# A change to a kernel

A Trainium2 kernel in raw Bass. Each change is traced through the code before it is run; then its result is given, and at the end why.

## The inputs

From the reference program:

~~~python
kernel_name = 'mk_prb_d1_jaxref_r8_0bf9f9'
~~~

The reference program's inputs, by name, type and shape:

~~~text
L0_attn_hidden_states: float32 [2, 1024, 512]
L0_attn_W_in: float32 [2048, 512]
L0_attn_conv_w: float32 [1024, 4]
L0_attn_conv_b: float32 [1024]
L0_attn_Wx: float32 [64, 1024]
L0_attn_dt_ln_w: float32 [32]
L0_attn_b_ln_w: float32 [16]
L0_attn_c_ln_w: float32 [16]
L0_attn_Wdt: float32 [1024, 32]
L0_attn_dt_bias: float32 [1024]
L0_attn_A: float32 [1024, 16]
L0_attn_D_param: float32 [1024]
L0_attn_W_out: float32 [512, 1024]
L0_ffn_qweight_gu: uint32 [64, 2752]
L0_ffn_qzeros_gu: uint32 [4, 344]
L0_ffn_scales_gu: float32 [4, 2752]
L0_ffn_g_idx_gu: int32 [512]
L0_ffn_qweight_down: uint32 [172, 512]
L0_ffn_qzeros_down: uint32 [10, 64]
L0_ffn_scales_down: float32 [10, 512]
L0_ffn_g_idx_down: int32 [1376]
~~~

## The kernel

This version passes the check below. Parts that the changes do not touch are left out, as marked.

~~~python
from contextlib import ExitStack
import concourse.bass as bass
from concourse import mybir
ALU = mybir.AluOpType
ACT = mybir.ActivationFunctionType
F32 = mybir.dt.float32
F32R = mybir.dt.float32r
U32 = mybir.dt.uint32
I32 = mybir.dt.int32
P = 128
T = 512
HID = 512
KT = HID // P
D = 1024
NC = D // P
N = 16
R = 32
XP = R + 2 * N
TAPS = 4
HALO = TAPS - 1
F = 1376
NF = -(-F // P)
# ... lines 23 to 27 left out
PAIR = 2
SPC = N // PAIR
STEPS = NC * SPC
FIRST = 0
NA, NBR = 4, 3
NDA, NHB = 4, 4
NGATE = 4
NCV = 3
# ... lines 36 to 52 stand in the diff
def at(steps, s):
# ... lines 54 to 91 stand in the diff
UNIT |= {("g", j): 3 * NC + 2 * j for j in range(NF)}
UNIT |= {("up", j): 3 * NC + 2 * j + 1 for j in range(NF)}
UNIT |= {("down", j): 3 * NC + 2 * NF + j for j in range(NF)}
UNITS = len(UNIT)
# ... lines 96 to 98 left out
def build(nc, x, W_in, conv_w, conv_b, Wx, dt_ln_w, b_ln_w, c_ln_w, Wdt, dt_bias, A, D_param, W_out,
          qw_gu, qz_gu, sc_gu, idx_gu, qw_d, qz_d, sc_d, idx_d, consts, out):
    tokens = x.shape[0] * x.shape[1]
# ... lines 102 to 108 stand in the diff
    with ctx:
        def sb(name, shape, dt=F32):
# ... lines 111 to 118 left out
        ring_a = sb("ring_a", [P, NA, 2, T], F32R)
        ring_b = sb("ring_b", [P, NBR, 2, T], F32R)
# ... lines 121 to 125 left out
        gate = sb("gate", [P, NGATE, T])
        ffn_e = sb("ffn_e", [P, T])
        ffn_g = sb("ffn_g", [P, T])
        ffn_u = sb("ffn_u", [P, T])
        h_hl = sb("h_hl", [P, 2, T], F32R)
# ... lines 131 to 150 left out
        shift = sb("shift", [P, 1], U32)
# ... lines 152 to 162 left out
        ps = ctx.enter_context(nc.psum_tensor("ps", [P, 8, T], F32))
        acc = ps[:, 0:4, :]
        PB = [ps[:, 4, :], ps[:, 5, :]]
# ... lines 166 to 175 left out
        stored = [sem(f"stored{k}") for k in range(4)]
        a_full = [sem(f"a_full{k}") for k in range(NA)]
        b_full = [sem(f"b_full{k}") for k in range(NBR)]
        wx_done = sem("wx_done")
        p_full = sem("p_full"); p_read = [sem("p_read0"), sem("p_read1")]
# ... lines 181 to 184 left out
        bc_stored = sem("bc_stored")
# ... lines 186 to 188 left out
        gate_ready = sem("gate_ready")
        h_ready = sem("h_ready"); hh_ready = sem("hh_ready"); hl_ready = sem("hl_ready")
        down_done = sem("down_done")
# ... lines 192 to 196 left out
        tok_full = [sem("tok_full0"), sem("tok_full1")]
        res_done = sem("res_done"); out_evac = sem("out_evac")
        tok_out = [sem("tok_out0"), sem("tok_out1")]
# ... lines 200 to 202 left out
        def chunk_no(i, c):
            return NC * i + (NC + c + 1)
        def added_no(i, s):
            return sum(PREADD) * i + sum(PREADD[k] if k >= 0 else 0 for k in range(s + 1)) if s >= 0 else (
                sum(PREADD) * i - sum(PREADD[k] for k in range(STEPS + s + 1, STEPS)))
        def limit(base, m):
            return cst[:, base:base + 1] if m is FIRST else cst[:, bass.ds(m + base, 1)]
# ... lines 210 to 238 stand in the diff
        wout_nat = bc_all[:, WORDS:WORDS + HID // P * D].rearrange("p (f d) -> p f d", f=HID // P)
        dword_tiles = [u, wout_nat[:, 0:HID // P, 0:HID]]
        dwords = [dword_tiles[j // NC][:, j % NC, :].bitcast(U32) for j in range(NF)]
# ... lines 242 to 260 left out
        STAGES = len(stage)
# ... lines 262 to 264 left out
        res_tile, out_tile = [conv[:, 2, :], e_cg[:]], [conv[:, 0, :], conv[:, 1, :]]
        DEQ = 3 * NC
        def unit_view(tile, n):
            kind, k = KIND[n]
            if kind in ("g", "up") and width(k) < P:
                return tile.rearrange("p a (k f) -> p a k f", k=KT)[:, :, :, 0:width(k)]
            if kind == "down":
                return tile[0:width(k)]
# ... lines 273 to 291 stand in the diff
                for tile, lo, hi in ((dword_tiles[0], 0, NC), (dword_tiles[1], NC, full)):
                    sp.dma_start(tile[r:P:8, 0:hi - lo, :].bitcast(U32),
                                 qw_d[P // 8 * lo:P // 8 * hi, :].rearrange("(j w) f -> w j f", w=P // 8)
# ... lines 295 to 303 stand in the diff
        @block.sync
        def _(sp):
            def load_x(m, block_no):
                for t in range(KT):
                    sp.dma_start(lnx[t], x_tok[block_no, t]).then_inc(ln_full, 16)
# ... lines 309 to 314 left out
            for n in range(UNITS):
                if n == NC:
# ... lines 317 to 319 left out
                    for r in range(8):
                        sp.dma_start(words[r:P:8, :, :],
                                     qw_gu.rearrange("(k w) f -> w k f", k=KT)).then_inc(words_full, 16)
                if n == DEQ + 1:
                    sp.wait_ge(prep_mm, DEQ)
                    load_down_words(sp)
                sp.wait_ge(prep_lo, n + 1)
# ... lines 327 to 380 stand in the diff
                for k, (a, b) in enumerate(((0, 0), (0, 1), (1, 0))):
                    last = nc.tensor.matmul(psum, stat(a), mov(b), start=start and k == 0, stop=stop and k == 2,
# ... lines 383 to 392 left out
            for n in range(UNITS):
# ... lines 394 to 409 left out
                for f in range(KT):
# ... lines 411 to 415 left out
                    elif kind in ("g", "up"):
                        col = (kind == "up") * F + k * P
                        rows = pick[:, f * P:(f + 1) * P]
# ... lines 419 to 422 left out
                if kind == "down":
                    rows = dpick[:, k * P:k * P + w]
                    nc.tensor.matmul(ps[0:w, n % 4, :], rows, dsc_parts, start=True, stop=True)
                    last = nc.tensor.matmul(ps[0:w, 4 + n % 4, :], rows, dz_rows, start=True, stop=True)
                last.then_inc(prep_mm, 1)
            pe.wait_ge(prep_lo, UNITS)
# ... lines 429 to 442 stand in the diff
                                  lambda b: xT[:, b, f, :], f == 0, f == KT - 1)
                last.then_inc(p_full, 1)
            def into_acc(ring, slot, rows, hl, last_of_block, done):
                for t in range(KT):
                    last = parts3(acc[:, t, :], lambda a: hl[0:rows, a, t * P:(t + 1) * P],
                                  lambda b: ring[0:rows, slot, b, :], False, last_of_block)
                last.then_inc(done, 1)
            def transposes(i, t):
                kind = ("xt", t)
                bank, _, _ = psum_use(i, kind)
                psum_free(pe, i, kind)
                for f in range(KT):
                    last = nc.tensor.transpose(PB[bank][:, f * P:(f + 1) * P], lnx[t][:, f * P:(f + 1) * P], ident)
                last.then_inc(p_full, 1)
            def x_project(m, c):
# ... lines 458 to 464 left out
            def mean_squares(i, m):
                bank, _, _ = psum_use(i, ("ms", 0))
                psum_free(pe, i, ("ms", 0))
                pe.wait_ge(sq_ready, m + 1)
                nc.tensor.matmul(PB[bank], mean_m[0:XP, :], sp_l[0:XP, 0, :], start=True, stop=True,
                                 skip_group_check=True).then_inc(p_full, 1)
            def delta_rows(i, c, m):
                bank, _, _ = psum_use(i, ("dtz", c))
                psum_free(pe, i, ("dtz", c))
                if m is not None:
# ... lines 475 to 493 stand in the diff
                    pe.wait_ge(pair_added, added_no(i, s))
                else:
                    pe.wait_ge(p_done, step_no(i, s))
                if g == 0:
                    pe.wait_ge(y_added, chunk_no(i, c - 1))
                pairs = 1 if PREADD[s] else PAIR
                for k in range(pairs):
# ... lines 501 to 516 stand in the diff
                for t in at(RES_STEP, s):
                    if t == 0:
                        pe.wait_ge(out_evac, KT * i + KT)
                    pe.wait_ge(tok_full[t % 2], 16 * (2 * i + (t // 2 + 1)))
# ... lines 521 to 551 stand in the diff
                for s in range(HEAD, STEPS):
                    step(i, s)
# ... lines 554 to 556 left out
        def _(act):
            links = [0, 0, 0]
            def link(ins, i):
                links[i is not None] += 1
                ins.then_inc(act_link, 1)
                n = links[i is not None]
                act.wait_ge(act_link, n if i is None else ACT_LINKS * i + (links[0] + n))
# ... lines 564 to 604 left out
            def x_high(i, t):
                bank, full, _ = psum_use(i, ("xt", t))
                act.wait_ge(p_full, full)
                nc.scalar.copy(xT[:, 0, :, t * P:(t + 1) * P],
                               PB[bank].rearrange("p (k t) -> p k t", k=KT)).then_inc(xh_ready, 1)
# ... lines 610 to 617 left out
            def u_tanh(m, c):
                act.wait_ge(cv_ready, NC * m + (c + 1))
                if m is not FIRST or c >= 1:
                    act.wait_ge(u_ready, NC * m + c)
                nc.scalar.activation(e_cg[:], conv[:, c % NCV, :], ACT.Tanh).then_inc(ue_ready, 1)
            def squares(m):
                act.wait_ge(wx_done, m + 1)
                if m is not FIRST:
                    act.wait_ge(delta_ready, NC // 2 * m)
                nc.scalar.activation(sp_l[0:XP, 0, :], M[0:XP, :], ACT.Square).then_inc(sq_ready, 1)
            def root_mean(i, m):
                bank, full, _ = psum_use(i, ("ms", 0))
                act.wait_ge(p_full, full)
                nc.scalar.activation(sp_l[0:XP, 0, :], PB[bank][0:XP, :], ACT.Sqrt,
                                     bias=eps_rms[0:XP, :]).then_inc(p_read[bank], 1)
            def store_bc(m):
                act.wait_ge(xdn_ready, m + 1)
                act.dma_start(bc_dram, xdn[R:XP, :]).then_inc(bc_stored, 16)
            def softplus(i, q, pairs, chunks):
# ... lines 637 to 645 left out
                for c in (2 * q, 2 * q + 1):
                    bank, _, read = psum_use(i, ("dtz", c))
# ... lines 648 to 650 left out
            def skip(i, c):
                act.wait_ge(yl_ready, chunk_no(i, c - 2))
                act.wait_ge(u_ready, NC * i + (c + 1))
                nc.scalar.activation(ud[:, c % 2, :], u[:, c % NC, :], ACT.Copy,
                                     scale=dpar[:, c % NC:c % NC + 1]).then_inc(ud_ready, 1)
            def y_high(i, c):
# ... lines 657 to 676 stand in the diff
                              ).then_inc(full[g], 16)
            def rows(i, g):
                act.wait_ge(dbu_done, step_no(i, g - SPC))
                broadcast(i, 0, B_bc, g, bb_full)
                act.wait_ge(p_done, step_no(i, g - SPC))
                broadcast(i, N, C_bc, g, cb_full)
            def rows_leave(i, ts):
                for t in ts:
                    if t == 0:
                        act.wait_ge(u_ready, NC * i + NC)
                        act.wait_ge(wout_done, chunk_no(i, -1))
                    if t >= 2:
                        act.wait_ge(tok_out[t % 2], 32 * i)
# ... lines 690 to 695 stand in the diff
                    rows(i, s + 2)
                if g == 0:
                    act.wait_ge(delta_ready, NC // 2 * i + (c // 2 + 1))
                act.wait_ge(nsum_done, step_no(i, s - NDA))
                for k in range(PAIR):
                    last = nc.scalar.activation(dA[:, s % NDA, k, :], delta[:, c % 4, :], ACT.Exp,
                                                scale=A_sb[:, c, g * PAIR + k:g * PAIR + k + 1])
# ... lines 703 to 732 stand in the diff
                    y_high(i, c - 1)
                if not first:
# ... lines 735 to 760 stand in the diff
            with act.Fori(0, BLOCKS) as i:
                links[1] = 0
# ... lines 763 to 772 left out
        def _(pool):
# ... lines 774 to 780 left out
            for n in range(DEQ, UNITS):
                pool.wait_ge(prep_hi, n + 1)
                nc.gpsimd.tensor_tensor(unit_view(stage[n % STAGES][:, 1:2, :], n),
                                        unit_view(w_deq[n % 2].rearrange("p (a t) -> p a t", a=1), n),
                                        unit_view(stage[n % STAGES][:, 0:1, :], n).bitcast(F32),
                                        ALU.subtract).then_inc(prep_lo, 1)
            pool.sem_inc(dbu_done, STEPS)
            pool.sem_inc(yl_ready, NC)
            def y_low(i, c):
# ... lines 790 to 795 stand in the diff
                    nc.gpsimd.tensor_tensor(dA[:, s % NDA, 0, :], dA[:, s % NDA, 0, :], dA[:, s % NDA, 1, :],
                                            ALU.add).then_inc(pair_added, 1)
            def step(i, s, first=False):
# ... lines 799 to 804 left out
                nc.gpsimd.tensor_tensor(hb[:, s % NHB, :, :], B_bc[:, g * PAIR:(g + 1) * PAIR, :],
                                        du[:, c % 2, :].unsqueeze(1).broadcast_to([P, PAIR, T]),
# ... lines 807 to 821 stand in the diff
                for s in range(HEAD, STEPS):
                    step(i, s)
# ... lines 824 to 826 left out
        def _(dve):
            links = [0, 0]
            def link(ins, i=None):
                links[i is not None] += 1
                ins.then_inc(vec_link, 1)
                n = links[i is not None]
                dve.wait_ge(vec_link, n if i is None else VEC_LINKS * i + (links[0] + n))
# ... lines 834 to 916 left out
            dve.sem_inc(scan_done, STEPS)
            dve.sem_inc(p_done, STEPS)
            dve.sem_inc(y_added, NC)
            dve.sem_inc(y_gated, NC)
# ... lines 921 to 927 stand in the diff
                                        xT[:, 0, :, t * P:(t + 1) * P].bitcast(F32), ALU.subtract
                                        ).then_inc(p_read[bank], 1)
                if t == KT - 1:
                    for b in range(2):
                        _, _, read = psum_use(i, ("xt", KT - 2 + b))
                        dve.wait_ge(p_read[psum_use(i, ("xt", KT - 2 + b))[0]], read)
                    dve.sem_inc(xt_ready, KT)
            def taps(i, m, c):
                bank, _, read = psum_use(i, ("u", c))
# ... lines 937 to 941 left out
                for k in range(TAPS - 1):
                    ins = nc.vector.scalar_tensor_tensor(conv[:, c % NCV, :], u_raw[:, c % NCV, k:k + T],
# ... lines 944 to 947 left out
            def u_silu(i, m, c):
                dve.wait_ge(ue_ready, NC * m + (c + 1))
                if m is not FIRST:
                    dve.wait_ge(ud_ready, NC * m + (c + 1))
                nc.vector.scalar_tensor_tensor(u[:, c, :], e_cg[:], 1.0, conv[:, c % NCV, :], ALU.add,
                                               ALU.mult).then_inc(u_ready, 1)
            def norm_rows(i, m):
                bank, _, read = psum_use(i, ("ms", 0))
# ... lines 956 to 961 left out
            def delta_pair(pairs, q=0):
                dve.wait_ge(sp_ready, pairs + 1)
                z = delta[:, q % 2 * 2:q % 2 * 2 + 2, :]
                nc.vector.scalar_tensor_tensor(z, z, 0.0, sp_l[:], ALU.max, ALU.add).then_inc(delta_ready, 1)
            def du_rows(c, chunks, pairs):
                if chunks is not FIRST:
                    dve.wait_ge(dbu_done, SPC * chunks + (STEPS - SPC))
                dve.wait_ge(delta_ready, pairs + 1)
# ... lines 970 to 985 stand in the diff
                n = c * N + g * PAIR
                return nc.vector.tensor_copy(carry[:, n:n + PAIR], hb[:, s % NHB, :, T - 1])
            def times_c(i, s):
                c, g = divmod(s, SPC)
                if c == 0:
# ... lines 991 to 996 stand in the diff
                dve.wait_ge(gate_ready, chunk_no(i, c))
                nc.vector.tensor_tensor(ud[:, c % 2, :], Y, ud[:, c % 2, :], ALU.add).then_inc(y_added, 1)
                dve.wait_ge(y_added, chunk_no(i, c))
                nc.vector.tensor_tensor(ud[:, c % 2, :], ud[:, c % 2, :], gate[:, c % NGATE, :],
                                        ALU.mult).then_inc(y_gated, 1)
            def step(i, s, first=False):
                loop = None if first else loop_block[0]
# ... lines 1004 to 1012 left out
                before = not first or s >= 1
                for k in range(PAIR):
# ... lines 1015 to 1019 left out
                    last = nc.vector.tensor_tensor_scan(hb[:, s % NHB, k, :], dA[:, s % NDA, k, :],
                                                        hb[:, s % NHB, k, :], carry[:, n:n + 1],
                                                        ALU.mult, ALU.add)
                last.then_inc(scan_done, 1)
# ... lines 1024 to 1062 stand in the diff
                links[1] = 0
                loop_block[0] = i
# ... lines 1065 to 1076 left out
    per = length // T
# ... lines 1078 to 1086 left out
def kernel(**inputs):
# ... lines 1088 to 1092 left out
    for name in _INS:
        a = np.ascontiguousarray(inputs[name])
        arrays[name] = a
        args.append(nc.dram_tensor(name, a.shape, mybir.dt.from_np(a.dtype), kind="ExternalInput").ap())
    shape = arrays[_INS[0]].shape
    arrays["consts"] = constants(shape[0], shape[1])
    args.append(nc.dram_tensor("consts", arrays["consts"].shape, F32, kind="ExternalInput").ap())
    args.append(nc.dram_tensor("out", shape, F32, kind="ExternalOutput").ap())
# ... lines 1101 to 1103 left out
~~~

## The check

Each version is built for the chip and then run in the instruction-level simulator with its race detector on. The run must end, and the outputs must be finite and agree with the reference within bounds. A version can fail by a data race, a semaphore race, a deadlock, NaN or inf, wrong values, a read of memory that it has not written, or a refusal by the build. The simulator fills memory that was never written with NaN and refuses most reads of bytes that still belong to an earlier tile.

## Change 1, to the kernel above

~~~diff
--- before.py
+++ after.py
@@ -36,17 +36,20 @@
 HEAD = 8
 POOL_LAG = 3
 SUM_LAG = 3
-FFN_STEP = [0] + [6 + (29 * j) // 9 for j in range(NF - 1)]
-DOWN_STEP = [8] + [s + 4 for s in FFN_STEP[1:]]
-GATE_STEP = [5 * c + 1 for c in range(NC)]
+G_STEP = [-6, 0] + [9 + (26 * j) // 8 for j in range(NF - 2)]
+UP_STEP = [s + 1 for s in G_STEP]
+RES_STEP = [8, 8, 8, 8]
+DOWN_STEP = [8, 11] + [s + 5 for s in G_STEP[2:]]
+HIGH_STEP = [-3, 9] + [s + 2 for s in UP_STEP[2:]]
+GATE_STEP = [-9, -7, -4, 4, 12, 20, 28, 36]
+EARLY = -10
 DTZ_STEP = [2 * SPC * q - 5 for q in range(1, NC // 2)]
-RES_STEP = [8, 8, 8, 8]
 LOAD_X_STEP = 9
 LN_STEP = 30
-XT_STEP = [37, 37, 38, 38]
-U_STEP = [40 + (3 * c) // 2 for c in range(NC)]
+XT_STEP = [39, 39, 40, 40]
+U_STEP = [42 + (10 * c) // 7 for c in range(NC)]
 WX_STEP = [s + 5 for s in U_STEP]
-MS_STEP = 57
+MS_STEP = 58
 DTZ0_STEP = 60
 WOUT_STEP = [SPC * (c + 1) + 5 for c in range(NC - 1)] + [5]
 PREADD = [s % 4 != 3 for s in range(STEPS)]
@@ -54,38 +57,33 @@
     return [n for n, x in enumerate(steps) if x == s]
 def width(j):
     return min(P, F - j * P)
-def psum_order():
-    order = []
-    for s in range(STEPS + 1):
-        for j in at(FFN_STEP, s):
-            order += [("g", j), ("up", j)]
-        order += [("gate", c) for c in at(GATE_STEP, s)]
-        for q in at(DTZ_STEP, s):
-            order += [("dtz", 2 * q + 2), ("dtz", 2 * q + 3)]
-        order += [("xt", t) for t in at(XT_STEP, s)]
-        order += [("u", c) for c in at(U_STEP, s)]
-        if s == MS_STEP:
-            order.append(("ms", 0))
-        if s == DTZ0_STEP:
-            order += [("dtz", 0), ("dtz", 1)]
+def block_items(s):
+    return ([("g", j) for j in at(G_STEP, s)] + [("up", j) for j in at(UP_STEP, s)]
+            + [("gate", c) for c in at(GATE_STEP, s)])
+def items(s):
+    order = block_items(s)
+    for q in at(DTZ_STEP, s):
+        order += [("dtz", 2 * q + 2), ("dtz", 2 * q + 3)]
+    order += [("down", j) for j in at(DOWN_STEP, s)]
+    order += [("xt", t) for t in at(XT_STEP, s)]
+    order += [("u", c) for c in at(U_STEP, s)]
+    if s == MS_STEP:
+        order.append(("ms", 0))
+    if s == DTZ0_STEP:
+        order += [("dtz", 0), ("dtz", 1)]
+    order += [("wout", c) for c in at(WOUT_STEP, s)]
+    if s - STEPS >= EARLY:
+        order += block_items(s - STEPS)
     return order
-FIRST_ORDER = [("xt", t) for t in range(KT)] + [("u", c) for c in range(NC)] + [("ms", 0), ("dtz", 0), ("dtz", 1)]
-BLOCK_ORDER = psum_order()
-def ring_a_order():
-    order = []
-    for s in range(STEPS + 1):
-        order += [("gate", c) for c in at(GATE_STEP, s)]
-        order += [("u", c) for c in at(U_STEP, s)]
-        order += [("wout", c) for c in at(WOUT_STEP, s)]
-    return order
-def ring_b_order():
-    order = []
-    for s in range(STEPS + 1):
-        for j in at(FFN_STEP, s):
-            order += [("g", j), ("up", j)]
-        order += [("down", j) for j in at(DOWN_STEP, s)]
-    return order
-RING_A, RING_B = ring_a_order(), ring_b_order()
+ITERATION = [*range(HEAD, STEPS), *range(HEAD)]
+ALL_ITEMS = [x for s in ITERATION for x in items(s)]
+AHEAD = {x for s in range(EARLY, HEAD) for x in block_items(s)} | {("wout", NC - 1)}
+E_ORDER = [x for s in range(EARLY, STEPS) for x in block_items(s) if x[0] != "up"]
+PSUM_ORDER = [x for x in ALL_ITEMS if x[0] not in ("down", "wout")]
+RING_A = [x for x in ALL_ITEMS if x[0] in ("gate", "u", "wout")]
+RING_B = [x for x in ALL_ITEMS if x[0] in ("g", "up", "down")]
+PSUM_PRE = PSUM_ORDER.index(("xt", 0))
+A_PRE, B_PRE = RING_A.index(("u", 0)), RING_B.index(("g", 0))
 UNIT = {("u", c): c for c in range(NC)}
 UNIT |= {("gate", c): NC + c for c in range(NC)}
 UNIT |= {("wout", c): 2 * NC + c for c in range(NC)}
@@ -102,7 +100,7 @@
     BLOCKS = tokens // T
     PER_SEQ = x.shape[1] // T
     assert BLOCKS > 0
-    assert len(RING_A) % NA == 0 and len(RING_B) % NBR == 0 and NC % NA == 0
+    assert len(RING_A) % NA == 0 and len(RING_B) % NBR == 0 and len(set(ALL_ITEMS)) == len(ALL_ITEMS)
     x_tok = x.rearrange("b (k t p) h -> (b k) t p h", p=P, t=T // P)
     out_tok = out.rearrange("b (k t p) h -> (b k) t p h", p=P, t=T // P)
     ctx = ExitStack()
@@ -210,29 +208,34 @@
         def wait(eng, semaphore, count):
             if not (isinstance(count, int) and count <= 0):
                 eng.wait_ge(semaphore, count)
+        def iteration(i, kind):
+            back = kind in AHEAD
+            return (0, -1) if i is None else (i, -back)
+        def psum_at(i, shift, kind):
+            pos = PSUM_ORDER.index(kind)
+            bank, size = pos % 2, len(PSUM_ORDER)
+            per = len(range(bank, size, 2))
+            prologue = len([k for k in range(PSUM_PRE, size) if k % 2 == bank])
+            return (bank, size * i + (size * shift + size - PSUM_PRE + pos + 1),
+                    per * i + (per * shift + prologue + pos // 2 + 1))
         def psum_use(i, kind):
-            order = FIRST_ORDER if i is None else BLOCK_ORDER
-            pos = order.index(kind)
-            bank = pos % 2
-            nth = pos // 2 + 1
-            if i is None:
-                return bank, pos + 1, nth
-            per = (len(BLOCK_ORDER) + 1 - bank) // 2
-            before = (len(FIRST_ORDER) + 1 - bank) // 2
-            return (bank, len(BLOCK_ORDER) * i + (len(FIRST_ORDER) + pos + 1),
-                    per * i + (before + nth))
+            return psum_at(*iteration(i, kind), kind)
         def psum_free(eng, i, kind):
             bank, _, nth = psum_use(i, kind)
             wait(eng, p_read[bank], nth - 1)
-        def a_use(i, kind):
-            if i is None:
-                return kind[1] % NA, kind[1]
-            k = RING_A.index(kind)
-            return k % NA, len(RING_A) * i + (NC + k)
-        def fill_count(i, kind):
-            if i is None:
-                return kind[1] // NA + 1
-            return len(RING_A) // NA * i + (NC // NA + RING_A.index(kind) // NA + 1)
+        def fill(ring, pre, slots, i, shift, kind):
+            pos = ring.index(kind)
+            per = len(ring) // slots
+            prologue = len([k for k in range(pre, len(ring)) if k % slots == pos % slots])
+            return pos % slots, per * i + (per * shift + prologue + pos // slots + 1)
+        def unit_slot(eng, i, kind):
+            if kind in RING_A:
+                slot, times = fill(RING_A, A_PRE, NA, *iteration(i, kind), kind)
+                eng.wait_ge(a_full[slot], 16 * times)
+                return ring_a, slot
+            slot, times = fill(RING_B, B_PRE, NBR, *iteration(i, kind), kind)
+            eng.wait_ge(b_full[slot], 16 * times)
+            return ring_b, slot
         WORDS = 2 * F * KT
         win_tiles = [ssm[:, 0:NC * HID].rearrange("p (r h) -> p r h", r=NC), u]
         words = bc_all[:, 0:WORDS].bitcast(U32).rearrange("p (k f) -> p k f", k=KT)
@@ -273,19 +276,15 @@
             return tile
         def unit_dram(n):
             return unit_view(units[n].rearrange("p (a t) -> p a t", a=2), n)
-        def unit_used(sp, i, kind, back=0):
+        def unit_used(sp, i, shift, kind):
             if kind[0] == "down":
-                wait(sp, down_done, NF * i + (kind[1] + 1 - NF * back))
+                wait(sp, down_done, NF * i + (NF * shift + kind[1] + 1))
             elif kind == ("wout", NC - 1):
-                wait(sp, wout_done, chunk_no(i, -1 - NC * back))
+                wait(sp, wout_done, chunk_no(i, NC * shift + NC - 1))
             elif kind[0] == "wout":
-                wait(sp, wout_done, chunk_no(i, kind[1] - NC * back))
+                wait(sp, wout_done, chunk_no(i, NC * shift + kind[1]))
             else:
-                wait(sp, p_full, len(BLOCK_ORDER) * i + (psum_use(0, kind)[1] - len(BLOCK_ORDER) * back))
-        def ring_b_step(kind):
-            return (DOWN_STEP if kind[0] == "down" else FFN_STEP)[kind[1]]
-        def ring_a_step(kind):
-            return {"gate": GATE_STEP, "u": U_STEP, "wout": WOUT_STEP}[kind[0]][kind[1]]
+                wait(sp, p_full, psum_at(i, shift, kind)[1])
         def load_down_words(sp):
             full = F // P
             for r in range(8):
@@ -295,9 +294,7 @@
                                  ).then_inc(dwords_full, 16)
                 sp.dma_start(dwords[full][r:F - full * P:8, :], qw_d[P // 8 * full:, :]).then_inc(dwords_full, 16)
         def out_project(pe, into_acc, i, c):
-            unit = ("wout", c % NC)
-            slot, _ = a_use(i, unit)
-            pe.wait_ge(a_full[slot], 16 * fill_count(i, unit))
+            _, slot = unit_slot(pe, i, ("wout", c % NC))
             pe.wait_ge(yl_ready, chunk_no(i, c))
             into_acc(ring_a, slot, P, y_hl, c == -1, wout_done)
         block = ctx.enter_context(nc.Block())
@@ -327,54 +324,35 @@
                 sp.dma_start(unit_dram(n), unit_view(stage[n % STAGES].bitcast(F32), n)).then_inc(stored[n % STAGES], 16)
             for k in range(STAGES):
                 sp.wait_ge(stored[k], 16 * len(range(k, UNITS, STAGES)))
-            def load_a(i, kind):
-                slot, use = a_use(i, kind)
-                if i is None:
-                    if use >= NA:
-                        sp.wait_ge(p_full, psum_use(None, ("u", use - NA))[1])
-                else:
-                    k = RING_A.index(kind)
-                    if k >= NA:
-                        unit_used(sp, i, RING_A[k - NA])
-                    elif isinstance(i, int):
-                        sp.wait_ge(p_full, psum_use(None, ("u", NC - NA + k))[1])
-                    else:
-                        unit_used(sp, i, RING_A[k - NA], 1)
-                n = UNIT[kind]
-                sp.dma_start(unit_view(ring_a[:, slot].bitcast(F32), n), unit_dram(n)).then_inc(a_full[slot], 16)
-            def step(i, s):
-                for n, kind in enumerate(RING_B):
-                    if ring_b_step(kind) == s:
-                        if n < NBR:
-                            wait(sp, down_done, NF * i)
-                        else:
-                            unit_used(sp, i, RING_B[n - NBR])
-                        sp.dma_start(unit_view(ring_b[:, n % NBR].bitcast(F32), UNIT[kind]),
-                                     unit_dram(UNIT[kind])).then_inc(b_full[n % NBR], 16)
-                for kind in RING_A:
-                    if ring_a_step(kind) == s:
-                        load_a(i, kind)
-                for t in at(RES_STEP, s):
-                    if t == 0:
-                        sp.wait_ge(u_ready, NC * i + NC)
-                    elif t >= 2:
-                        sp.wait_ge(res_done, KT * i + (t - 1))
-                    sp.dma_start(res_tile[t % 2], x_tok[i, t]).then_inc(tok_full[t % 2], 16)
-                if s == LOAD_X_STEP:
-                    following = sp.snap((i + 1) % BLOCKS)
-                    sp.wait_ge(res_done, KT * i + KT)
-                    sp.wait_ge(tok_out[0], 32 * i + 16)
-                    sp.wait_ge(tok_out[1], 32 * i + 16)
-                    load_x(i + 1, following)
-            for c in range(NC):
-                load_a(None, ("u", c))
-            for s in range(HEAD):
-                step(0, s)
+            def load(i, shift, kind):
+                ring, pre, slots, tile, full = ((RING_A, A_PRE, NA, ring_a, a_full) if kind in RING_A
+                                                else (RING_B, B_PRE, NBR, ring_b, b_full))
+                pos, n = ring.index(kind), UNIT[kind]
+                before = pos - slots
+                if not (shift and before < pre):
+                    unit_used(sp, i, shift - (before < 0), ring[before])
+                sp.dma_start(unit_view(tile[:, pos % slots].bitcast(F32), n), unit_dram(n)).then_inc(
+                    full[pos % slots], 16)
+            for kind in ALL_ITEMS[ALL_ITEMS.index(("u", 0)):]:
+                if kind in UNIT:
+                    load(0, -1, kind)
             with sp.Fori(0, BLOCKS) as i:
-                for s in range(HEAD, STEPS):
-                    step(i, s)
-                for s in range(HEAD):
-                    step(i + 1, s)
+                for s in ITERATION:
+                    for t in at(RES_STEP, s):
+                        if t == 0:
+                            sp.wait_ge(u_ready, NC * i + NC)
+                        elif t >= 2:
+                            sp.wait_ge(res_done, KT * i + (t - 1))
+                        sp.dma_start(res_tile[t % 2], x_tok[i, t]).then_inc(tok_full[t % 2], 16)
+                    if s == LOAD_X_STEP:
+                        following = sp.snap((i + 1) % BLOCKS)
+                        sp.wait_ge(res_done, KT * i + KT)
+                        sp.wait_ge(tok_out[0], 32 * i + 16)
+                        sp.wait_ge(tok_out[1], 32 * i + 16)
+                        load_x(i + 1, following)
+                    for kind in items(s):
+                        if kind in UNIT:
+                            load(i, 0, kind)
         @block.tensor
         def _(pe):
             def parts3(psum, stat, mov, start, stop):
@@ -429,14 +407,7 @@
             pe.sem_inc(nsum_done, STEPS)
             pe.sem_inc(wout_done, NC)
             def project(i, kind, bank, w):
-                ring = ring_b if kind[0] in ("g", "up") else ring_a
-                if ring is ring_a:
-                    slot, _ = a_use(i, kind)
-                    pe.wait_ge(a_full[slot], 16 * fill_count(i, kind))
-                else:
-                    n = RING_B.index(kind)
-                    slot = n % NBR
-                    pe.wait_ge(b_full[slot], 16 * (len(RING_B) // NBR * i + (n // NBR + 1)))
+                ring, slot = unit_slot(pe, i, kind)
                 psum_free(pe, i, kind)
                 for f in range(KT):
                     last = parts3(PB[bank][0:w, :], lambda a: ring[:, slot, a, f * P:f * P + w],
@@ -475,19 +446,6 @@
                     pe.wait_ge(xdn_ready, m + 1)
                 nc.tensor.matmul(PB[bank], WdtT[:, c * P:(c + 1) * P], xdn[:], start=True, stop=True,
                                  skip_group_check=True).then_inc(p_full, 1)
-            for t in range(KT):
-                if t == 0:
-                    pe.wait_ge(ln_norm, 1)
-                transposes(None, t)
-            pe.wait_ge(xt_ready, KT)
-            for c in range(NC):
-                bank, _, _ = psum_use(None, ("u", c))
-                project(None, ("u", c), bank, P)
-            for c in range(NC):
-                x_project(0, c)
-            mean_squares(None, 0)
-            delta_rows(None, 0, 0)
-            delta_rows(None, 1, 0)
             def state_sum(i, s):
                 c, g = divmod(s, SPC)
                 if PREADD[s]:
@@ -501,16 +459,31 @@
                     last = nc.tensor.matmul(Y, ident, dA[:, s % NDA, k, :], start=(g == 0 and k == 0),
                                             stop=(g == SPC - 1 and k == pairs - 1), skip_group_check=True)
                 last.then_inc(nsum_done, 1)
+            def mlp(i, s):
+                for kind in block_items(s):
+                    bank, _, _ = psum_use(i, kind)
+                    project(i, kind, bank, width(kind[1]) if kind[0] in ("g", "up") else P)
+            def front(i, m, s):
+                for t in at(XT_STEP, s):
+                    if t == 0:
+                        pe.wait_ge(ln_norm, m + 1)
+                    transposes(i, t)
+                for c in at(U_STEP, s):
+                    if c == 0:
+                        pe.wait_ge(xt_ready, KT * m + KT)
+                    bank, _, _ = psum_use(i, ("u", c))
+                    project(i, ("u", c), bank, P)
+                for c in at(WX_STEP, s):
+                    x_project(m, c)
+                if s == MS_STEP:
+                    mean_squares(i, m)
+                if s == DTZ0_STEP:
+                    delta_rows(i, 0, m)
+                    delta_rows(i, 1, m)
             def step(i, s, first=False):
                 if not first or s >= SUM_LAG:
                     state_sum(i, s - SUM_LAG)
-                for j in at(FFN_STEP, s):
-                    for kind in (("g", j), ("up", j)):
-                        bank, _, _ = psum_use(i, kind)
-                        project(i, kind, bank, width(j))
-                for c in at(GATE_STEP, s):
-                    bank, _, _ = psum_use(i, ("gate", c))
-                    project(i, ("gate", c), bank, P)
+                mlp(i, s)
                 for q in at(DTZ_STEP, s):
                     delta_rows(i, 2 * q + 2, None)
                     delta_rows(i, 2 * q + 3, None)
@@ -521,31 +494,22 @@
                     nc.tensor.matmul(acc[:, t, :], ident, res_tile[t % 2], start=True, stop=False,
                                      skip_group_check=True).then_inc(res_done, 1)
                 for j in at(DOWN_STEP, s):
-                    n = RING_B.index(("down", j))
-                    pe.wait_ge(b_full[n % NBR], 16 * (len(RING_B) // NBR * i + (n // NBR + 1)))
+                    _, slot = unit_slot(pe, i, ("down", j))
                     pe.wait_ge(hl_ready, NF * i + (j + 1))
-                    into_acc(ring_b, n % NBR, width(j), h_hl, False, down_done)
-                for t in at(XT_STEP, s):
-                    if t == 0:
-                        pe.wait_ge(ln_norm, i + 2)
-                    transposes(i, t)
-                for c in at(U_STEP, s):
-                    if c == 0:
-                        pe.wait_ge(xt_ready, KT * i + 2 * KT)
-                    bank, _, _ = psum_use(i, ("u", c))
-                    project(i, ("u", c), bank, P)
-                for c in at(WX_STEP, s):
-                    x_project(i + 1, c)
-                if s == MS_STEP:
-                    mean_squares(i, i + 1)
-                if s == DTZ0_STEP:
-                    delta_rows(i, 0, i + 1)
-                    delta_rows(i, 1, i + 1)
+                    into_acc(ring_b, slot, width(j), h_hl, False, down_done)
+                if s >= HEAD:
+                    front(i, i + 1, s)
                 for c in at(WOUT_STEP, s):
                     if c < NC - 1:
                         out_project(pe, into_acc, i, c)
                     elif not first:
                         out_project(pe, into_acc, i, -1)
+                if s - STEPS >= EARLY:
+                    mlp(i + 1, s - STEPS)
+            for s in range(XT_STEP[0], STEPS):
+                front(None, FIRST, s)
+                if s - STEPS >= EARLY:
+                    mlp(0, s - STEPS)
             for s in range(HEAD):
                 step(0, s, True)
             with pe.Fori(0, BLOCKS) as i:
@@ -657,20 +621,6 @@
                 act.wait_ge(y_gated, chunk_no(i, c))
                 act.wait_ge(wout_done, chunk_no(i, c - 1))
                 nc.scalar.copy(y_hl[:, 0, :], ud[:, c % 2, :]).then_inc(yh_ready, 1)
-            for k in range(STAGES):
-                act.wait_ge(stored[k], 16 * len(range(k, UNITS, STAGES)))
-            for t in range(KT):
-                x_high(None, t)
-            for c in range(NC + 1):
-                if c < NC:
-                    u_evacuate(None, FIRST, c)
-                if c >= 1:
-                    u_tanh(FIRST, c - 1)
-            squares(FIRST)
-            root_mean(None, FIRST)
-            store_bc(FIRST)
-            softplus(None, 0, 0, 0)
-            skip(0, 0)
             def broadcast(i, rows, tile, g, full):
                 act.dma_start(tile[:, g * PAIR:(g + 1) * PAIR, :],
                               bc_dram[rows + g * PAIR:rows + (g + 1) * PAIR, :].partition_broadcast(P)
@@ -690,6 +640,57 @@
                     nc.scalar.copy(out_tile[t % 2], acc[:, t, :]).then_inc(out_evac, 1)
                     act.wait_ge(out_evac, KT * i + (t + 1))
                     act.dma_start(out_tok[loop_block[0], t], out_tile[t % 2]).then_inc(tok_out[t % 2], 16)
+            def tanh_buffer_free(i, kind):
+                pos = E_ORDER.index(kind)
+                before, n = E_ORDER[pos - 1]
+                if before == "g":
+                    wait(act, h_ready, NF * i + (n + 1 - NF * (pos == 0)))
+                else:
+                    act.wait_ge(gate_ready, chunk_no(i, n - NC * (pos == 0)))
+            def mlp(i, s):
+                for j in at(G_STEP, s - 1):
+                    w = width(j)
+                    bank, full, _ = psum_use(i, ("g", j))
+                    act.wait_ge(p_full, full)
+                    wait(act, hl_ready, NF * i + j)
+                    tanh_buffer_free(i, ("g", j))
+                    nc.scalar.activation(ffn_e[0:w, :], PB[bank][0:w, :], ACT.Tanh, scale=0.5)
+                    nc.scalar.mul(ffn_g[0:w, :], PB[bank][0:w, :], 0.5).then_inc(p_read[bank], 1)
+                for j in at(UP_STEP, s - 1):
+                    w = width(j)
+                    bank, full, _ = psum_use(i, ("up", j))
+                    act.wait_ge(p_full, full)
+                    nc.scalar.copy(ffn_u[0:w, :], PB[bank][0:w, :]).then_inc(p_read[bank], 1)
+                for j in at(HIGH_STEP, s):
+                    w = width(j)
+                    act.wait_ge(h_ready, NF * i + (j + 1))
+                    wait(act, down_done, NF * i + j)
+                    nc.scalar.copy(h_hl[0:w, 0, :], ffn_u[0:w, :]).then_inc(hh_ready, 1)
+                for c in at(GATE_STEP, s - 1):
+                    bank, full, _ = psum_use(i, ("gate", c))
+                    act.wait_ge(p_full, full)
+                    tanh_buffer_free(i, ("gate", c))
+                    act.wait_ge(y_gated, chunk_no(i, c - NGATE))
+                    nc.scalar.activation(ffn_e[:], PB[bank], ACT.Tanh, scale=0.5)
+                    nc.scalar.mul(gate[:, c % NGATE, :], PB[bank], 0.5).then_inc(p_read[bank], 1)
+            def front(i, m, s):
+                for t in at(XT_STEP, s - 1):
+                    x_high(i, t)
+                for c in at(U_STEP, s - 1):
+                    u_evacuate(i, m, c)
+                for c in at(U_STEP, s - 3):
+                    u_tanh(m, c)
+                if s == MS_STEP:
+                    squares(m)
+                    root_mean(i, m)
+                if s == DTZ0_STEP:
+                    store_bc(m)
+                if s == DTZ0_STEP + 1:
+                    softplus(i, 0, NC // 2 * m, NC * m - 2)
+                if s == DTZ0_STEP + 2:
+                    act.wait_ge(bc_stored, 16 * (m + 1))
+                    rows(m, 0)
+                    rows(m, 1)
             def step(i, s, first=False):
                 c, g = divmod(s, SPC)
                 if s + 2 < SPC:
@@ -703,30 +704,7 @@
                 last.then_inc(exp_done, 1)
                 if g == 6:
                     skip(i, c + 1)
-                for j in at(FFN_STEP, s - 1):
-                    w = width(j)
-                    bank, full, _ = psum_use(i, ("g", j))
-                    act.wait_ge(p_full, full)
-                    wait(act, hl_ready, NF * i + j)
-                    wait(act, gate_ready, chunk_no(i, -1) + sum(x < s - 1 for x in GATE_STEP))
-                    nc.scalar.activation(ffn_e[0:w, :], PB[bank][0:w, :], ACT.Tanh, scale=0.5)
-                    nc.scalar.mul(ffn_g[0:w, :], PB[bank][0:w, :], 0.5).then_inc(p_read[bank], 1)
-                    bank, full, _ = psum_use(i, ("up", j))
-                    act.wait_ge(p_full, full)
-                    nc.scalar.copy(ffn_u[0:w, :], PB[bank][0:w, :]).then_inc(p_read[bank], 1)
-                for j in at(FFN_STEP, s - 2):
-                    w = width(j)
-                    act.wait_ge(h_ready, NF * i + (j + 1))
-                    wait(act, down_done, NF * i + j)
-                    nc.scalar.copy(h_hl[0:w, 0, :], ffn_u[0:w, :]).then_inc(hh_ready, 1)
-                for cc in at(GATE_STEP, s - 1):
-                    bank, full, _ = psum_use(i, ("gate", cc))
-                    act.wait_ge(p_full, full)
-                    act.wait_ge(gate_ready, chunk_no(i, cc - 1))
-                    wait(act, h_ready, NF * i + sum(x <= s - 1 for x in FFN_STEP))
-                    act.wait_ge(y_gated, chunk_no(i, cc - NGATE))
-                    nc.scalar.activation(ffn_e[:], PB[bank], ACT.Tanh, scale=0.5)
-                    nc.scalar.mul(gate[:, cc % NGATE, :], PB[bank], 0.5).then_inc(p_read[bank], 1)
+                mlp(i, s)
                 for q in at(DTZ_STEP, s - 1):
                     softplus(i, q + 1, NC // 2 * i + (q + 1), NC * i + max(2 * q, 1))
                 if g == 4 and not (first and c == 0):
@@ -735,26 +713,17 @@
                     rows_leave(i, {6: (0, 1), 7: (2, 3)}.get(s, ()))
                 if s == LN_STEP + 1:
                     layer_norm(i + 1)
-                for t in at(XT_STEP, s - 1):
-                    x_high(i, t)
-                for cc in at(U_STEP, s - 1):
-                    u_evacuate(i, i + 1, cc)
-                for cc in at(U_STEP, s - 3):
-                    u_tanh(i + 1, cc)
-                if s == MS_STEP:
-                    squares(i + 1)
-                    root_mean(i, i + 1)
-                if s == DTZ0_STEP:
-                    store_bc(i + 1)
-                if s == DTZ0_STEP + 1:
-                    softplus(i, 0, NC // 2 * (i + 1), NC * i + (NC - 2))
-                if s == DTZ0_STEP + 2:
-                    act.wait_ge(bc_stored, 16 * (i + 2))
-                    rows(i + 1, 0)
-                    rows(i + 1, 1)
-            act.wait_ge(bc_stored, 16)
-            rows(0, 0)
-            rows(0, 1)
+                if s >= HEAD:
+                    front(i, i + 1, s)
+                if s - STEPS >= EARLY:
+                    mlp(i + 1, s - STEPS)
+            for k in range(STAGES):
+                act.wait_ge(stored[k], 16 * len(range(k, UNITS, STAGES)))
+            for s in range(XT_STEP[0], STEPS):
+                front(None, FIRST, s)
+                if s - STEPS >= EARLY:
+                    mlp(0, s - STEPS)
+            skip(0, 0)
             loop_block = [None]
             for s in range(HEAD):
                 step(0, s, True)
@@ -790,6 +759,12 @@
                 pool.wait_ge(yh_ready, chunk_no(i, c))
                 nc.gpsimd.tensor_tensor(y_hl[:, 1, :], ud[:, c % 2, :], y_hl[:, 0, :].bitcast(F32),
                                         ALU.subtract).then_inc(yl_ready, 1)
+            def mlp(i, s):
+                for j in at(HIGH_STEP, s):
+                    w = width(j)
+                    pool.wait_ge(hh_ready, NF * i + (j + 1))
+                    nc.gpsimd.tensor_tensor(h_hl[0:w, 1, :], ffn_u[0:w, :], h_hl[0:w, 0, :].bitcast(F32),
+                                            ALU.subtract).then_inc(hl_ready, 1)
             def pair_sum(i, s):
                 if PREADD[s]:
                     pool.wait_ge(p_done, step_no(i, s))
@@ -807,15 +782,15 @@
                                         ALU.mult).then_inc(dbu_done, 1)
                 if not first or s >= POOL_LAG:
                     pair_sum(i, s - POOL_LAG)
-                for j in at(FFN_STEP, s - 3):
-                    w = width(j)
-                    pool.wait_ge(hh_ready, NF * i + (j + 1))
-                    nc.gpsimd.tensor_tensor(h_hl[0:w, 1, :], ffn_u[0:w, :], h_hl[0:w, 0, :].bitcast(F32),
-                                            ALU.subtract).then_inc(hl_ready, 1)
+                mlp(i, s)
                 if g == 4 and not (first and c == 0):
                     y_low(i, c - 1)
                 if s == LN_STEP:
                     rsqrt_var(i + 1)
+                if s - STEPS >= EARLY:
+                    mlp(i + 1, s - STEPS)
+            for s in range(EARLY, 0):
+                mlp(0, s)
             for s in range(HEAD):
                 step(0, s, True)
             with pool.Fori(0, BLOCKS) as i:
@@ -921,7 +896,7 @@
             dve.sem_inc(gate_ready, NC)
             def x_low(i, t):
                 bank, _, _ = psum_use(i, ("xt", t))
-                m_count = (t + 1) if i is None else KT * (i + 1) + (t + 1)
+                m_count = (t + 1) if i is None else KT * i + (KT + t + 1)
                 dve.wait_ge(xh_ready, m_count)
                 nc.vector.tensor_tensor(xT[:, 1, :, t * P:(t + 1) * P],
                                         PB[bank].rearrange("p (k t) -> p k t", k=KT),
@@ -970,16 +945,6 @@
                 dve.wait_ge(u_ready, chunks + 1)
                 nc.vector.tensor_tensor(du[:, c % 2, :], delta[:, c % 4, :], u[:, c, :],
                                         ALU.mult).then_inc(du_ready, 1)
-            for t in range(KT):
-                x_low(None, t)
-            for c in range(NC + 1):
-                if c < NC:
-                    taps(None, FIRST, c)
-                if c >= 1:
-                    u_silu(None, FIRST, c - 1)
-            norm_rows(None, FIRST)
-            delta_pair(FIRST)
-            du_rows(0, FIRST, FIRST)
             def keep_state(i, s):
                 c, g = divmod(s % STEPS, SPC)
                 dve.wait_ge(scan_done, step_no(i, s))
@@ -991,6 +956,35 @@
                     dve.wait_ge(cb_full[g], 16 * (i + 1))
                 nc.vector.tensor_tensor(dA[:, s % NDA, :, :], hb[:, s % NHB, :, :],
                                         C_bc[:, g * PAIR:(g + 1) * PAIR, :], ALU.mult).then_inc(p_done, 1)
+            loop_block = [None]
+            def mlp(i, s):
+                for j in at(UP_STEP, s - 1):
+                    w = width(j)
+                    for kind in (("g", j), ("up", j)):
+                        bank, _, read = psum_use(i, kind)
+                        dve.wait_ge(p_read[bank], read)
+                    link(nc.vector.scalar_tensor_tensor(ffn_g[0:w, :], ffn_e[0:w, :], 1.0, ffn_g[0:w, :],
+                                                        ALU.add, ALU.mult), loop_block[0])
+                    nc.vector.tensor_tensor(ffn_u[0:w, :], ffn_g[0:w, :], ffn_u[0:w, :],
+                                            ALU.mult).then_inc(h_ready, 1)
+                for c in at(GATE_STEP, s - 1):
+                    bank, _, read = psum_use(i, ("gate", c))
+                    dve.wait_ge(p_read[bank], read)
+                    nc.vector.scalar_tensor_tensor(gate[:, c % NGATE, :], ffn_e[:], 1.0, gate[:, c % NGATE, :],
+                                                   ALU.add, ALU.mult).then_inc(gate_ready, 1)
+            def front(i, m, s):
+                for t in at(XT_STEP, s - 1):
+                    x_low(i, t)
+                for c in at(U_STEP, s - 2):
+                    taps(i, m, c)
+                for c in at(U_STEP, s - 4):
+                    u_silu(i, m, c)
+                if s == MS_STEP + 1:
+                    norm_rows(i, m)
+                if s == DTZ0_STEP + 2:
+                    delta_pair(NC // 2 * m)
+                if s == STEPS - 1:
+                    du_rows(0, NC * m, NC // 2 * m)
             def gated_y(i, c):
                 dve.wait_ge(nsum_done, step_no(i, SPC * (c + 1) - 1))
                 dve.wait_ge(ud_ready, chunk_no(i, c))
@@ -1024,39 +1018,21 @@
                 if before:
                     dve.wait_ge(vec_link, mark if loop is None else VEC_LINKS * loop + (links[0] + mark))
                     times_c(i, s - 1)
-                for j in at(FFN_STEP, s - 1):
-                    w = width(j)
-                    for kind in (("g", j), ("up", j)):
-                        bank, _, read = psum_use(i, kind)
-                        dve.wait_ge(p_read[bank], read)
-                    link(nc.vector.scalar_tensor_tensor(ffn_g[0:w, :], ffn_e[0:w, :], 1.0, ffn_g[0:w, :],
-                                                        ALU.add, ALU.mult), loop)
-                    nc.vector.tensor_tensor(ffn_u[0:w, :], ffn_g[0:w, :], ffn_u[0:w, :],
-                                            ALU.mult).then_inc(h_ready, 1)
-                for cc in at(GATE_STEP, s - 1):
-                    bank, _, read = psum_use(i, ("gate", cc))
-                    dve.wait_ge(p_read[bank], read)
-                    nc.vector.scalar_tensor_tensor(gate[:, cc % NGATE, :], ffn_e[:], 1.0, gate[:, cc % NGATE, :],
-                                                   ALU.add, ALU.mult).then_inc(gate_ready, 1)
+                mlp(i, s)
                 for q in at(DTZ_STEP, s - 2):
                     delta_pair(NC // 2 * i + (q + 1), q + 1)
                 if g == 5 and c < NC - 1:
                     du_rows(c + 1, NC * i + (c + 1), NC // 2 * i + (c + 1) // 2)
                 if s == LN_STEP:
                     ln_statistics(i, i + 1)
-                for t in at(XT_STEP, s - 1):
-                    x_low(i, t)
-                for cc in at(U_STEP, s - 2):
-                    taps(i, i + 1, cc)
-                for cc in at(U_STEP, s - 4):
-                    u_silu(i, i + 1, cc)
-                if s == MS_STEP + 1:
-                    norm_rows(i, i + 1)
-                if s == DTZ0_STEP + 2:
-                    delta_pair(NC // 2 * (i + 1))
-                if s == STEPS - 1:
-                    du_rows(0, NC * (i + 1), NC // 2 * (i + 1))
-            loop_block = [None]
+                if s >= HEAD:
+                    front(i, i + 1, s)
+                if s - STEPS >= EARLY:
+                    mlp(i + 1, s - STEPS)
+            for s in range(XT_STEP[0], STEPS):
+                front(None, FIRST, s)
+                if s - STEPS >= EARLY:
+                    mlp(0, s - STEPS)
             for s in range(HEAD):
                 step(0, s, True)
             with dve.Fori(0, BLOCKS) as i:
~~~

### Trace

1. Hunks, in order.
- Constants: new `G_STEP`, `UP_STEP`, `HIGH_STEP`, `GATE_STEP`, `EARLY`, with XT, U and MS moved.
- One item list `ALL_ITEMS` replaces the separate orders. From it come `PSUM_ORDER`, `RING_A` and `RING_B`.
- `psum_at`, `fill` and `unit_slot` compute bank and slot counts for `p_full`, `p_read`, `a_full` and `b_full`.
- `unit_used` and sync `load` are reworked, with a prologue from ("u",0).
- PE: `mlp` and `front` are factored out, and `mlp(i + 1, ...)` is called from s=54.
- ACT: `tanh_buffer_free`, `mlp` and `front`. The up copy moves to `UP_STEP`, on buffer `ffn_u`.
- Pool: the low part moves to `HIGH_STEP`.
- DVE: `mlp` is keyed on `UP_STEP`, and `front` is factored out.

2. The numbers. NC=8, SPC=8, STEPS=64, NF=11.
- G = -6, 0, 9, 12, 15, 18, 22, 25, 28, 31, 35.
- UP = -5, 1, 10, 13, 16, 19, 23, 26, 29, 32, 36.
- HIGH = -3, 9, 12, 15, 18, 21, 25, 28, 31, 34, 38.
- DOWN = 8, 11, 14, 17, 20, 23, 27, 30, 33, 36, 40.
- GATE = -9, -7, -4, 4, 12, 20, 28, 36.
- U = 42, 43, 44, 46, 47, 49, 50, 52.
- WOUT = 13, 21, 29, 37, 45, 53, 61, 5.

RING_A has 24 entries (a multiple of 4) and RING_B 33 (a multiple of 3). Items are unique, so the assert holds.

3. Do the ring B counts agree? The tail of RING_B is g0 (pos 29), up0 (30), g1 (31), up1 (32), and `B_PRE`=29. Prologue fills are slots 2, 0, 1, 2. For g0, `fill` gives -11+2+9+1=1. For up1 it gives -11+2+10+1=2. For down0 in block 0, slot 0, it gives 1+0+1=2. The up1 load has before=29, not below pre, so it waits for g0's `p_full`. These close.

4. Do the PSUM counts agree? PSUM_ORDER has 51 items: 11+11+8+8+4+8+1. Bank 0 takes 26 and bank 1 takes 25. PE `step` issues `mlp`, dtz, down, `front`, wout, then `mlp(i + 1, ...)`, which is the order of `items`. The prologue starts at xt0, which is `PSUM_PRE`, so its first count is 51*(-1)+51-PRE+PRE+1=1. Counts match.

5. Is ring A safe in the prologue? From pos 8 the order is u0, u1, u2, wout4 (11), u3, u4, u5, u6 (15), u7, wout5 (17), gate0, gate1, gate2, wout6 (21), gate3, wout7. PE never uses the prologue's wout4. u6 goes to the same slot 3, behind `wait(sp, wout_done, chunk_no(i, NC * shift + kind[1]))` = 5, already met by `pe.sem_inc(wout_done, NC)`. The only waits between the two DMAs are for u0, u1 and u2 being used, all loaded before wout4. No printed wait observes wout4's landing before u6 is issued. The Trainium skill's DMA page says that DMAs through the same engine are not ordered in completion. This is a possible write-write race. PE's wait for u6 is 32, so its count is sound. The earlier version also loads an unread wout7 and relies on a pre-raised `wout_done`, but there res-tile loads issued later on the same queue are awaited in between. Whether the detector orders two DMAs of one queue is not shown.

6. Does the early work start cleanly on ACT? E_ORDER is gate0, gate1, g0, gate2, g1, gate3, g2, g3, gate4, g4, and so on. For gate0, pos is 0 and the predecessor is gate7. The wait is `gate_ready` ≥ `chunk_no(0, -1)`=8, met by `dve.sem_inc(gate_ready, NC)`. gate1 waits for 9, which DVE gives after gate0. g0's tanh runs at s=-5 and up0's copy at s=-4. DVE raises `h_ready` to 1 at s=-4. ACT handles gate2 at s=-3 and waits for `h_ready` ≥ 1, raised from work already issued. The early part advances.

7. Steps 1 to 11 of block 0. g1's tanh runs at s=1, and up1's copy at s=2 lets `h_ready` reach 2. gate3 is handled at s=5 and needs `h_ready` ≥ 2, which is satisfied. HIGH 1 is at s=9 and ACT reaches g2 at s=10. g2 waits for `hl_ready` ≥ 2, which Pool gives at s=9 of its own queue. up2's copy at s=11 takes `h_ready` to 3. Nothing blocks here.

8. First loop trip, s=13 on ACT with i=0. `for j in at(G_STEP, s - 1)` takes j=3 (G=12). It waits for `hl_ready` ≥ 3, supplied from HIGH 2 at s=12, then writes `ffn_e` and evacuates g3. `at(UP_STEP, 12)` is empty because up3 sits at 13, and `at(HIGH_STEP, 13)` is empty. `at(GATE_STEP, 12)` takes c=4 and calls `tanh_buffer_free(i, ("gate", 4))`.
- Which entry precedes it? `block_items(12)` lists g before gate, and E_ORDER drops "up", so `before, n` = "g", 3.
- The wait is `wait(act, h_ready, NF * i + (n + 1 - NF * (pos == 0)))` = `h_ready` ≥ 4.

9. Who can raise `h_ready` to 4? Only DVE `mlp`, with j=3 under `at(UP_STEP, s - 1)`, at s=14. Before it stands `for kind in (("g", j), ("up", j))` with `dve.wait_ge(p_read[bank], read)`. PSUM positions: g2 0, up2 1, dtz4 2, dtz5 3, g3 4, gate4 5, up3 6. up3 is in bank 0, the very next use of it after g3. Its `p_read[0]` increment comes from ACT's `nc.scalar.copy(ffn_u[0:w, :], PB[bank][0:w, :]).then_inc(p_read[bank], 1)` in `mlp(i, 14)`, behind the blocked wait. Could another increment fill in? The next bank 0 use is freed only by later items, each needing `psum_free`. Could `h_ready` be pre-raised? The HIGH wait `act.wait_ge(h_ready, NF * i + (j + 1))` counts from zero, and the printed pre-raises do not name it.

10. The cycle: ACT (gate4 at s=13) needs DVE's h3. DVE needs up3's evacuation, and that copy is later in ACT's own in-order stream. PE can finish up3 at s=13, which does not help. The earlier version evacuated g and up in one ACT step before the gate, so its equivalent wait could be met. G=28 with gate6=28 repeats the pattern.

11. Remaining places. With `m` = 0, `m is FIRST` still holds in `front`. `softplus` now receives `NC * m - 2` = -2 in the prologue, where it received 0. The lines using `chunks` are left out, so nothing is concluded. `du_rows(0, 0, 0)` keeps the FIRST path. `KT * i + (KT + t + 1)` equals the former count.

12. Weighing: step 5 is a possible race, met earlier but dependent on how DMAs of one queue are ordered. Steps 8 to 10 form a cycle certain on every schedule, in the first loop iteration at s=13. The forecast is that ACT, then DVE and the rest, stop for ever.

Verdict before the run: it deadlocks (chance of passing: 3 in 100).

### Result

The version deadlocked.

~~~text
DeadlockException: Deadlock detected!
simulate(): machine quiescent with 47 timeline(s) still parked — deadlock:
  core 0 I-221: parked on SemWait { wait: SyncWait { sync_type: semaphore, id: 132, ant_name: Some("p_full"), wait_mode: sem_ge_imm, wait_value: Some(8), wait_reg: None }, receive_overhead_ns: 0 }
  core 0 I-2837: parked on SemWait { wait: SyncWait { sync_type: semaphore, id: 132, ant_name: Some("p_full"), wait_mode: sem_ge_imm, wait_value: Some(8), wait_reg: None }, receive_overhead_ns: 8 }
  core 0 I-4071: parked on SemWait { wait: SyncWait { sync_type: semaphore, id: 169, ant_name: Some("hh_ready"), wait_mode: sem_ge_imm, wait_value: Some(1), wait_reg: None }, receive_overhead_ns: 35 }
  core 0 I-4979: parked on SemWait { wait: SyncWait { sync_type: semaphore, id: 134, ant_name: Some("p_read1"), wait_mode: sem_ge_imm, wait_value: Some(4), wait_reg: None }, receive_overhead_ns: 7 }
[cut]
~~~

## Trying a fix

Two waits in the message want `p_full` ≥ 8 and one wants `p_read1` ≥ 4: the counts of ("u", 1). It is position 33 and `PSUM_PRE` is 26, so `psum_at` gives 8 and 4. The change put `XT_STEP` before step 43, and `PSUM_ORDER` now counts dtz6 and dtz7 (31, 32) in a prologue whose `front` never issues them. PE would need `p_read[1]` = 3 when only xt1 and xt3 supply 2, so `hh_ready` never comes. The counts must omit both skipped entries. Hidden behind this: the gate4 cycle of steps 8 to 10, with its gate6 repeat, and step 5's race, which wout5 and wout6 repeat. The gates move behind their up units, and unread wout loads are awaited. The old `softplus` argument 0 returns too.

~~~diff
--- before.py
+++ after.py
@@ -42,5 +42,5 @@
 DOWN_STEP = [8, 11] + [s + 5 for s in G_STEP[2:]]
 HIGH_STEP = [-3, 9] + [s + 2 for s in UP_STEP[2:]]
-GATE_STEP = [-9, -7, -4, 4, 12, 20, 28, 36]
+GATE_STEP = [-9, -7, -4, 4, 13, 20, 29, 36]
 EARLY = -10
 DTZ_STEP = [2 * SPC * q - 5 for q in range(1, NC // 2)]
@@ -216,6 +216,9 @@
             bank, size = pos % 2, len(PSUM_ORDER)
             per = len(range(bank, size, 2))
-            prologue = len([k for k in range(PSUM_PRE, size) if k % 2 == bank])
-            return (bank, size * i + (size * shift + size - PSUM_PRE + pos + 1),
+            skipped = [k for k in range(PSUM_PRE, size) if PSUM_ORDER[k][0] == "dtz" and PSUM_ORDER[k][1] >= 2
+                       and not (shift and k > pos)]
+            prologue = (len([k for k in range(PSUM_PRE, size) if k % 2 == bank])
+                        - len([k for k in skipped if k % 2 == bank]))
+            return (bank, size * i + (size * shift + size - PSUM_PRE - len(skipped) + pos + 1),
                     per * i + (per * shift + prologue + pos // 2 + 1))
         def psum_use(i, kind):
@@ -332,4 +335,7 @@
                 if not (shift and before < pre):
                     unit_used(sp, i, shift - (before < 0), ring[before])
+                    if shift and ring[before][0] == "wout":
+                        slot, times = fill(ring, pre, slots, i, shift, ring[before])
+                        sp.wait_ge(full[slot], 16 * times)
                 sp.dma_start(unit_view(tile[:, pos % slots].bitcast(F32), n), unit_dram(n)).then_inc(
                     full[pos % slots], 16)
@@ -687,5 +693,5 @@
                     store_bc(m)
                 if s == DTZ0_STEP + 1:
-                    softplus(i, 0, NC // 2 * m, NC * m - 2)
+                    softplus(i, 0, NC // 2 * m, FIRST if m is FIRST else NC * m - 2)
                 if s == DTZ0_STEP + 2:
                     act.wait_ge(bc_stored, 16 * (m + 1))
~~~

u1 now gets `p_full` 6 and waits for `p_read[1]` ≥ 2, which xt1 and xt3 supply; the loop counts drop by two, one per bank. Gates at 13 and 29 follow up3 and up8, so `h_ready` 4 and 9 can arrive, and the order of `RING_A` stays. The new waits on `a_full` want 16 and 48, both already issued. The risk is a further fault in left-out lines or a race in the early work. Chance of passing: 70 in 100.

The patched version passed the check.

The run confirms the patch as a whole, in the simulator and not on a chip; no hunk was tested alone. It cures the fault and keeps the early work, with gate4 and gate6 one step later than in change 1. The wout loads that the prologue never reads remain. "Unread wout loads are awaited" holds only for wout4 and wout5: the new wait is under `if shift`, so wout0 and wout1 of the first loop trip are loaded over wout6 and wout7 without it, though res-tile loads issued in between on the same queue are awaited. "The change put `XT_STEP` before step 43" is false: it was 37 and 38 before; the single list started at xt0 set the fault off. The `softplus` hunk guesses at left-out lines.

## Why change 1 failed

The rule comes from the code: the count that a wait asks for must be reachable by the increments of work that is issued, together with any `sem_inc` that stands in for work that is not. `FIRST_ORDER` protected the prologue before, having no dtz6 or dtz7 in it. For the hidden cycle, `ffn_e` is held from a g unit's tanh until DVE has read it, and DVE reads it only after the up copy, so no gate that waits for that `h_ready` may stand before the up copy in ACT's stream. For the race, a DMA's write after an earlier DMA's write to the same bytes on the same queue is unordered without a completion wait. A chip would hang on the same waits (not run).

The trace in hindsight. The outcome was right by a wrong cause: the stop is at u1 in the prologue. Steps 8 to 10 decided the forecast; their cycle at s=13 follows from the printed code but was not reached, and the patched version lacks it, with gates at 13 and 29.

Step 4, "Counts match": `psum_at` gives u1 8, while u1 is PE's sixth prologue use. Step 2 never listed `DTZ_STEP`.
Step 6, "The early part advances": PE stops before it.
Step 9, "dtz4 2, dtz5 3": they are dtz2 and dtz3, since `at` returns indices from 0.
Step 12, "in the first loop iteration at s=13": the prologue stops first.

Step 5's race was not tested alone; the patched version waits for the unread wout4 and wout5 before it loads their slots again, and its pass does not show whether it needed to. Step 11 left `chunks` open on unprinted lines, and the run does not show whether -2 would have done harm.

To carry over. When one order list replaces separate prologue and loop lists, check that every entry after the prologue's starting index is really issued in the prologue, made up for by a `sem_inc`, or left out of the counts, since each phantom entry that is counted raises the later counts taken from that list.
